# A change to a kernel

A Trainium2 kernel in Tile for eight cores. Each change is traced through the code before it is run; then its result is given, and at the end why.

## The inputs

From the reference program:

~~~python
kernel_name = 'mk_audio_tower_d1_tok_audfeat1024_r4_31e672'
~~~

The reference program's inputs, by name, type and shape, before any split over the cores:

~~~text
x: bfloat16 [32, 375, 80]
L0_tok_W1: bfloat16 [640, 256]
L0_tok_b1: bfloat16 [256]
L0_tok_W2: bfloat16 [256, 256]
L0_tok_b2: bfloat16 [256]
L0_tok_gamma: bfloat16 [256]
L0_tok_beta: bfloat16 [256]
L0_attn_kernel: bfloat16 [3, 16, 256, 64]
L0_attn_WO: bfloat16 [1, 1024, 256]
L0_ffn_shared_up: bfloat16 [1, 256, 1024]
L0_ffn_shared_down: bfloat16 [1, 1024, 256]
L0_ffn_routed_up: bfloat16 [8, 256, 1024]
L0_ffn_routed_down: bfloat16 [8, 1024, 256]
L0_ffn_router_w: bfloat16 [256, 8]
~~~

## The kernel

This version passes the check below.

~~~python
from contextlib import ExitStack
import concourse.bass as bass
import concourse.tile as tile
from concourse import mybir
BF = mybir.dt.bfloat16
F32 = mybir.dt.float32
ACT = mybir.ActivationFunctionType
ALU = mybir.AluOpType
AX = mybir.AxisListType
B, S, H, D = 4, 93, 16, 64
T = B * S
NO = 11
NB = 8 + NO
POOL_COPIES = (0, 1, 2, 5, 8)
SCATTER_AT = {9: (0,), 10: (1,), 11: (2,), 12: (3,), 13: (4,), 14: (5,), 15: (6,), 17: (7,), 19: (8,)}
COPY_AT = {6: (3,), 7: (4,), 9: (6, 5), 11: (8,), 12: (7,), 13: (9,), 15: (10,)}
NS = NB * 64
F16 = mybir.dt.float16
I32 = mybir.dt.int32
TT = 124
EPS = 1e-5
GROUPS = [list(range(8))]
def input_shard_spec():
    return {"x": (("core_a", "core_b", "hbm"), None, None)}
LIMIT = 40.0
def sync_dep(tc, inst, on, kind=mybir.DependencyClass.Sync):
    tc.add_manual_dep(inst.ins, on.ins.name, mybir.DependencyInfo(kind, mybir.DependencyReason.DATA), reason="order")
def kernel(tc, ins, outs):
    nc = tc.nc
    out = outs[0]
    with (
        tc.sbuf_pool(name="w", bufs=1) as wp,
        tc.sbuf_pool(name="s", bufs=1) as sp,
    ):
        es = ExitStack()
        ep = es.enter_context(tc.sbuf_pool(name="e", bufs=1))
        x = ins["x"]
        xs = ep.tile([94, B, 320], BF, name="xs")
        nc.vector.memset(xs[64:94, :, 240:320], 0.0)
        nc.sync.dma_start(out=xs[0:93, :, :], in_=x[:, 0:372, :].rearrange("b (j f) d -> j b (f d)", f=4))
        CH = [(0, 107), (107, 107), (214, 106)]
        w1 = ep.tile([107, 3, 2, 256], BF, name="w1")
        W1 = ins["L0_tok_W1"].rearrange("(h r) n -> r h n", h=2)
        vec = ep.tile([4, 256], BF, name="vec")
        w2 = ep.tile([128, 2, 256], BF, name="w2")
        for c, (o, n) in enumerate(CH):
            (nc.sync if c == 1 else nc.scalar).dma_start(out=w1[0:n, c, :, :], in_=W1[o:o + n])
        nc.scalar.dma_start(out=xs[93:94, :, 0:240], in_=x[:, 372:375, :].rearrange("b f d -> b (f d)").unsqueeze(0))
        nc.sync.dma_start(out=w2[:], in_=ins["L0_tok_W2"].rearrange("(k p) n -> p k n", p=128))
        nc.scalar.preload_act_table_set("natural_log_exp_and_others")
        wqk = ep.tile([128, 2, 2, 1024], BF, name="wqk")
        wqkv = ep.tile([128, 3, 16, 2, 64], BF, name="wqkv")
        wo = wp.tile([128, 8, 256], BF, name="wo")
        rw = wp.tile([128, 2, 8], BF, name="rw")
        up0 = wp.tile([128, 2, 1024], BF, name="up0")
        dn0 = wp.tile([128, 8, 256], BF, name="dn0")
        wr = wp.tile([128, 8, 4096], BF, name="wr")
        for i in range(3):
            nc.sync.dma_start(out=wqkv[:, i].rearrange("p h k d -> p h (k d)"),
                              in_=ins["L0_attn_kernel"][i].rearrange("h (p k) d -> p h (k d)", k=2))
        def late_loads(after):
            wov = ins["L0_attn_WO"][0].rearrange("(d p two) m -> two d p m", two=2, p=8)
            ds = [nc.sync.dma_start(out=wo[t * 64:(t + 1) * 64, :, :], in_=wov[t]) for t in range(2)]
            ds.append(nc.sync.dma_start(out=rw[:], in_=ins["L0_ffn_router_w"].rearrange("(k p) e -> p k e", p=128)))
            for e in range(9):
                us = ins["L0_ffn_shared_up"][0] if e == 0 else ins["L0_ffn_routed_up"][e - 1]
                dd = ins["L0_ffn_shared_down"][0] if e == 0 else ins["L0_ffn_routed_down"][e - 1]
                ds.append(nc.sync.dma_start(out=up0[:] if e == 0 else wr[:, e - 1, 0:2048].rearrange("p (k f) -> p k f", k=2),
                                            in_=us.rearrange("(k p) f -> p k f", p=128)))
                ds.append(nc.sync.dma_start(out=dn0[:] if e == 0 else wr[:, e - 1, 2048:4096].rearrange("p (k m) -> p k m", k=8),
                                            in_=dd.rearrange("(k p) m -> p k m", p=128)))
            for d in ds:
                sync_dep(tc, d, after)
        identf = wp.tile([128, 128], F32, name="identf")
        nc.gpsimd.memset(identf[:], 0.0)
        nc.gpsimd.affine_select(out=identf[:], in_=identf[:], compare_op=ALU.not_equal, fill=1.0, base=0,
                                pattern=[[-1, 128]], channel_multiplier=1)
        for i, nm in enumerate(["L0_tok_b1", "L0_tok_b2", "L0_tok_gamma", "L0_tok_beta"]):
            nc.gpsimd.dma_start(out=vec[i:i + 1, :], in_=ins[nm].rearrange("(a p) -> a p", a=1))
        ident = wp.tile([128, 128], BF, name="ident")
        nc.vector.tensor_copy(ident[:], identf[:])
        ones = wp.tile([128, 128], BF, name="ones")
        nc.vector.memset(ones[:], 1.0)
        onesm = wp.tile([128, 128], BF, name="onesm")
        nc.vector.memset(onesm[:], 1.0 / 256)
        onesf = wp.tile([128, 1], F32, name="onesf")
        nc.vector.memset(onesf[:], 1.0)
        onesff = wp.tile([128, 128], F32, name="onesff")
        nc.vector.memset(onesff[:], 1.0)
        mhalf = wp.tile([128, 2], F32, name="mhalf")
        nc.vector.memset(mhalf[:], -0.5)
        epsc = wp.tile([128, 1], F32, name="epsc")
        nc.vector.memset(epsc[:], EPS)
        seli = wp.tile([32, 4], I32, name="seli")
        nc.gpsimd.iota(seli[:], [[-1, 4]], base=4, channel_multiplier=1)
        sel = wp.tile([32, 4], F32, name="sel")
        nc.vector.tensor_scalar(out=seli[:], in0=seli[:], scalar1=3, scalar2=None, op0=ALU.bitwise_and)
        nc.vector.tensor_scalar(out=sel[:], in0=seli[:], scalar1=0.0, scalar2=0.125, op0=ALU.is_equal, op1=ALU.mult)
        iotaS = wp.tile([128, NS], F16, name="iotaS")
        io8 = wp.tile([128, 8], F32, name="io8")
        io64 = wp.tile([128, 5], F32, name="io64")
        iob = wp.tile([1, NO], F32, name="iob")
        tri = wp.tile([128, 128], BF, name="tri")
        v = ep.tile([93, B, 16, 65], BF, name="v")
        def more_constants():
            nc.gpsimd.memset(v[:, :, :, 64:65], 1.0)
            nc.gpsimd.iota(iotaS[:], [[1, NS]], base=0, channel_multiplier=0, allow_small_or_imprecise_dtypes=True)
            nc.gpsimd.iota(io8[:], [[1, 8]], base=0, channel_multiplier=0, allow_small_or_imprecise_dtypes=True)
            nc.gpsimd.iota(io64[:], [[64, 5]], base=64, channel_multiplier=0, allow_small_or_imprecise_dtypes=True)
            nc.gpsimd.iota(iob[:], [[1, NO]], base=7, channel_multiplier=0, allow_small_or_imprecise_dtypes=True)
            nc.gpsimd.memset(tri[:], 1.0)
            nc.gpsimd.affine_select(out=tri[:], in_=tri[:], compare_op=ALU.is_gt, fill=0.0, base=0,
                                    pattern=[[1, 128]], channel_multiplier=-1)
        more_constants()
        wsq = ep.tile([128, 2], F32, name="wsq")
        junk = ep.tile([128, 2048], BF, name="junk")
        xT = ep.tile([107, 3, B, 94], BF, name="xT")
        hT = ep.tile([128, 2, T], F32, name="hT")
        hhi = sp.tile([128, 2, T], BF, name="hhi")
        hlo = sp.tile([128, 2, T], BF, name="hlo")
        xn = sp.tile([128, 2, T], BF, name="xn")
        with tc.psum_pool(name="p1", bufs=1) as pp:
            pwm = pp.tile([128, 128], F32, name="pwm")
            def warm(n, after=None):
                for _ in range(n):
                    mm = nc.tensor.matmul(pwm[:], ones[:], ones[:], start=True, stop=True)
                    if after is not None:
                        sync_dep(tc, mm, after)
            warm(42)
            for c, (o, n) in enumerate(CH):
                pt = pp.tile([107, B, 94], BF, name="pt", bufs=2)
                for b in range(B):
                    nc.tensor.transpose(pt[0:n, b, :], xs[:, b, o:o + n], ident[0:94, 0:94])
                (nc.vector.tensor_copy if c != 1 else nc.scalar.copy)(xT[0:n, c, :, :], pt[0:n, :, :])
            pv = pp.tile([128, 4, 4], BF, name="pv", tag="sm")
            for m in range(2):
                nc.tensor.transpose(pv[:, m, :], vec[:, m * 128:(m + 1) * 128], ident[0:4, 0:4])
                nc.tensor.transpose(pv[:, 2 + m, :], vec[:, m:256:2], ident[0:4, 0:4])
            vecT = sp.tile([128, 4, 4], F32, name="vecT")
            nc.vector.tensor_copy(vecT[:], pv[:])
            h1f = ep.tile([128, 2, T], F32, name="h1f")
            h1h = ep.tile([128, 2, T], BF, name="h1h")
            h1l = ep.tile([128, 2, T], BF, name="h1l")
            for m in range(2):
                ph = pp.tile([128, T], F32, name="ph", bufs=2)
                i = 0
                for c, (o, n) in enumerate(CH):
                    for hf in range(2):
                        nc.tensor.matmul(ph[:].rearrange("p (b s) -> p b s", b=B),
                                         w1[0:n, c, hf, m * 128:(m + 1) * 128],
                                         xT[0:n, c, :, hf:hf + 93], start=i == 0, stop=i == 5)
                        i += 1
                nc.scalar.activation(h1f[:, m, :], ph[:], ACT.Relu, bias=vecT[:, m, 0:1])
                nc.vector.tensor_copy(h1h[:, m, :], h1f[:, m, :])
                nc.vector.tensor_tensor(h1l[:, m, :], h1f[:, m, :], h1h[:, m, :], ALU.subtract)
            h2 = ep.tile([128, 2, T], F32, name="h2")
            st6 = ep.tile([128, 2, 6], F32, name="st6")
            mv = ep.tile([128, 2, 2], F32, name="mv")
            msm = ep.tile([128, 2], F32, name="msm")
            phs = [pp.tile([128, T], F32, name="ph", bufs=2) for m in range(2)]
            for m in range(2):
                ph = phs[m]
                i = 0
                for src in (h1h, h1l):
                    for k in range(2):
                        mm = nc.tensor.matmul(ph[:], w2[:, k, m:256:2], src[:, k, :], start=i == 0, stop=i == 3)
                        i += 1
                rl = nc.scalar.activation(h2[:, m, :], ph[:], ACT.Relu, bias=vecT[:, 2 + m, 1:2])
                nc.vector.bn_stats(st6[:, m, :], h2[:, m, :])
                nc.vector.bn_aggr(mv[:, m, :], st6[:, m, :])
            nc.vector.tensor_tensor(msm[:], mv[:, :, 0], mv[:, :, 0], ALU.mult)
            nc.vector.tensor_tensor(mv[:, :, 1], mv[:, :, 1], msm[:], ALU.add)
            ps4 = pp.tile([4, 128], F32, name="ps4", tag="sm")
            nc.tensor.transpose(ps4[:], mv[:].rearrange("p a b -> p (a b)"), identf[:])
            mine = ep.tile([4, 128], F32, name="mine")
            mi = nc.vector.tensor_copy(mine[:], ps4[:])
            every = ep.tile([32, 128], F32, name="every")
            with tc.collective(replica_groups=GROUPS, shared_outs=[every[:]], sems=1) as cc:
                (recv,) = cc.sems
                inc = cc.remote_dma_broadcast_einops(every[:], mine[:], remote_sem=recv, repeat="R p f -> S (R p) f")
                cc.wait_inc(recv, inc, acquire=[every[:]])
            for i in range(2):
                for k in range(2):
                    cpy = nc.vector.tensor_copy(wqk[:, i, k, :].rearrange("p (h d) -> p h d", d=64), wqkv[:, i, :, k, :])
                    sync_dep(tc, cpy, mi, mybir.DependencyClass.NoSync)
            for i in range(2):
                sq = nc.scalar.activation(junk[:], wqkv[:, i].rearrange("p h k d -> p (h k d)"), ACT.Square, accum_out=wsq[:, i:i + 1])
                sync_dep(tc, sq, rl, mybir.DependencyClass.NoSync)
            warm(14, after=mi)
            pg = pp.tile([128, 2, 2], F32, name="pg", tag="sm")
            nc.tensor.matmul(pg[:].rearrange("p a b -> p (a b)"), every[:], sel[:], start=True, stop=True)
            g = ep.tile([128, 2, 2], F32, name="g")
            gi = nc.vector.tensor_copy(g[:], pg[:])
            late_loads(gi)
            warm(38, after=gi)
            var = ep.tile([128, 2], F32, name="var")
            ab = ep.tile([128, 2, 2], F32, name="ab")
            nc.vector.tensor_tensor(var[:], g[:, :, 0], g[:, :, 0], ALU.mult)
            nc.vector.tensor_tensor(var[:], g[:, :, 1], var[:], ALU.subtract)
            nc.scalar.activation(var[:], var[:], ACT.Ln, bias=epsc[:])
            nc.scalar.activation(var[:], var[:], ACT.Exp, scale=-0.5)
            nc.vector.tensor_tensor(ab[:, 0, :], var[:], vecT[:, 2:4, 2], ALU.mult)
            nc.vector.tensor_tensor(ab[:, 1, :], g[:, :, 0], ab[:, 0, :], ALU.mult)
            nc.vector.tensor_tensor(ab[:, 1, :], vecT[:, 2:4, 3], ab[:, 1, :], ALU.subtract)
            hsq = ep.tile([128, 2, T], BF, name="hsq")
            for m in range(2):
                nc.vector.tensor_scalar(out=hhi[:, m, :], in0=h2[:, m, :], scalar1=ab[:, 0, m:m + 1], scalar2=ab[:, 1, m:m + 1],
                                        op0=ALU.mult, op1=ALU.add)
            nc.scalar.activation(hsq[:, 0, :], h2[:, 0, :], ACT.Square, scale=ab[:, 0, 0:1], bias=ab[:, 1, 0:1])
            nc.vector.tensor_tensor(hsq[:, 1, :], hhi[:, 1, :], hhi[:, 1, :], ALU.mult)
            for m in range(2):
                if m == 0:
                    nc.scalar.activation(hT[:, m, :], h2[:, m, :], ACT.Identity, scale=ab[:, 0, m:m + 1], bias=ab[:, 1, m:m + 1])
                else:
                    nc.vector.tensor_scalar(out=hT[:, m, :], in0=h2[:, m, :], scalar1=ab[:, 0, m:m + 1], scalar2=ab[:, 1, m:m + 1],
                                            op0=ALU.mult, op1=ALU.add)
                nc.gpsimd.tensor_tensor(hlo[:, m, :], hT[:, m, :], hhi[:, m, :], ALU.subtract)
            pm = pp.tile([128, T], F32, name="pm")
            pq = pp.tile([128, T], F32, name="pq")
            for k in range(2):
                nc.tensor.matmul(pm[:], onesm[:], hhi[:, k, :], start=k == 0, stop=k == 1)
            for k in range(2):
                hq = nc.tensor.matmul(pq[:], onesm[:], hsq[:, k, :], start=k == 0, stop=k == 1)
            warm(34, after=hq)
            msq = ep.tile([128, T], F32, name="msq")
            rstd = ep.tile([128, T], F32, name="rstd")
            rstdb = ep.tile([128, T], BF, name="rstdb")
            cen = ep.tile([128, 2, T], BF, name="cen")
            HV = [slice(0, 186), slice(186, 372)]
            for hs in HV:
                nc.scalar.activation(msq[:, hs], pm[:, hs], ACT.Square)
                nc.vector.tensor_tensor(rstd[:, hs], pq[:, hs], msq[:, hs], ALU.subtract)
                nc.scalar.activation(rstd[:, hs], rstd[:, hs], ACT.Ln, bias=epsc[:])
                nc.scalar.activation(rstdb[:, hs], rstd[:, hs], ACT.Exp, scale=-0.5)
            for m in range(2):
                nc.vector.tensor_tensor(cen[:, m, :], hT[:, m, :], pm[:], ALU.subtract)
            for hs in HV:
                nc.vector.tensor_tensor(xn[:, :, hs], cen[:, :, hs], rstdb[:, hs].unsqueeze(1).broadcast_to([128, 2, 186]), ALU.mult)
        flag = sp.tile([1, 1], I32, name="flag")
        acc = sp.tile([128, 3, 256], F32, name="acc")
        ob = sp.tile([128, 3, 256], BF, name="ob")
        xfb = sp.tile([128, 3, 256], BF, name="xfb")
        xTh = sp.tile([128, 2, T], BF, name="xTh")
        lg = sp.tile([124, 3, 8], F32, name="lg")
        m8 = sp.tile([124, 3, 8], F32, name="m8")
        ix = sp.tile([124, 3, 8], mybir.dt.uint32, name="ix")
        def attn_tiles():
            return (ep.tile([128, 2, 8, T], BF, name="qk"), ep.tile([93, B, 1024], BF, name="an"), ep.tile([128, 8, T], BF, name="attnT"),
                    ep.tile([128, 3, 256], F32, name="xf"), ep.tile([128, 2, T], BF, name="xTl"))
        qk, an, attnT, xf, xTl = attn_tiles()
        with tc.psum_pool(name="p2", bufs=1) as pp:
            def attn_pv(b, q, pT):
                for hv in range(2):
                    po = pp.tile([93, 2, 2, 65], F32, name="po", tag="A", bufs=3)
                    for j in range(2):
                        for par in range(2):
                            jj = q * 4 + hv * 2 + j
                            nc.tensor.matmul(po[:, j, par, :], pT[:, par, hv * 2 + j, :], v[:, b, jj * 2 + par, :], start=True, stop=True)
                    rc = ep.tile([93, 4], F32, name="rc", bufs=2)
                    pf = po[:].rearrange("p a b c -> p (a b) c")
                    nc.vector.reciprocal(rc[:], pf[:, :, 64])
                    h0 = q * 8 + hv * 4
                    nc.vector.tensor_tensor(an[:, b, h0 * 64:h0 * 64 + 256].rearrange("p (h d) -> p h d", d=64), pf[:, :, 0:64],
                                            rc[:].unsqueeze(2).broadcast_to([93, 4, 64]), ALU.mult)
            def attn_tr(b):
                pt = pp.tile([128, 8, 94], BF, name="pt", tag="x", bufs=1)
                for p in range(8):
                    nc.tensor.transpose(pt[:, p, 0:93], an[:, b, p * 128:(p + 1) * 128], ident[0:93, 0:93])
                nc.scalar.copy(attnT[:, :, b * S:(b + 1) * S], pt[:, :, 0:93])
            m2s, r2s, phs2 = {}, {}, {}
            def ln2_mm(t):
                ts = slice(t * TT, (t + 1) * TT)
                ph = phs2[t] = pp.tile([124, 256], F32, name="ph", tag="A", bufs=3)
                for src in (hhi, hlo):
                    for m in range(2):
                        nc.tensor.matmul(ph[:, m:256:2], src[:, m, ts], ident[:], start=src is hhi and m == 0, stop=False)
                for p in range(8):
                    nc.tensor.matmul(ph[:], attnT[:, p, ts], wo[:, p, :], start=False, stop=p == 7)
            def ln2_stats(t):
                s6 = ep.tile([124, 6], F32, name="s6", bufs=2)
                m2 = m2s[t] = ep.tile([124, 2], F32, name="m2", bufs=3)
                r2 = r2s[t] = ep.tile([124, 1], F32, name="r2", bufs=3)
                nc.vector.bn_stats(s6[:], phs2[t][:])
                nc.vector.bn_aggr(m2[:], s6[:])
                nc.vector.tensor_scalar(out=r2[:], in0=m2[:, 1:2], scalar1=EPS, scalar2=None, op0=ALU.add)
                nc.gpsimd.tensor_tensor(r2[:], r2[:], mhalf[0:124, 0:1], ALU.pow)
            def ln2_xf(t):
                nc.vector.tensor_scalar(out=xf[0:124, t, :], in0=phs2[t][:], scalar1=m2s[t][:, 0:1], scalar2=r2s[t][:],
                                        op0=ALU.subtract, op1=ALU.mult)
                nc.scalar.copy(acc[0:124, t, :], phs2[t][:])
                nc.gpsimd.tensor_tensor(acc[0:124, t, :], acc[0:124, t, :], xf[0:124, t, :], ALU.add)
            def ln2_tr(t):
                ts = slice(t * TT, (t + 1) * TT)
                px = pp.tile([128, 2, TT], F32, name="px", tag="x", bufs=1)
                for k in range(2):
                    nc.tensor.transpose(px[:, k, :], xf[0:124, t, k * 128:(k + 1) * 128], identf[0:124, 0:124])
                nc.scalar.copy(xTh[:, :, ts], px[:])
                nc.vector.tensor_tensor(xTl[:, :, ts], px[:], xTh[:, :, ts], ALU.subtract)
                nc.scalar.copy(xfb[0:124, t, :], xf[0:124, t, :])
            def ln2_lg(t):
                ts = slice(t * TT, (t + 1) * TT)
                pl = pp.tile([124, 8], F32, name="pl", tag="A", bufs=3)
                i = 0
                for src in (xTh, xTl):
                    for k in range(2):
                        nc.tensor.matmul(pl[:], src[:, k, ts], rw[:, k, :], start=i == 0, stop=i == 3)
                        i += 1
                nc.vector.tensor_copy(lg[:, t, :], pl[:])
                nc.vector.max(m8[:, t, :], lg[:, t, :])
                nc.vector.max_index(ix[:, t, :], m8[:, t, :], lg[:, t, :])
            def project_qk():
                for j in range(8):
                    for i in range(2):
                        pq = pp.tile([128, T], F32, name="pq", tag="A", bufs=3)
                        for k in range(2):
                            nc.tensor.matmul(pq[:], wqk[:, i, k, j * 128:(j + 1) * 128], xn[:, k, :], start=k == 0, stop=k == 1)
                        (nc.vector.tensor_copy if i else nc.scalar.copy)(qk[:, i, j, :], pq[:])
            project_qk()
            def v_half(b, j):
                pq = pp.tile([93, 512], F32, name="pvv", tag="A", bufs=3)
                for k in range(2):
                    nc.tensor.matmul(pq[:], xn[:, k, b * S:(b + 1) * S], wqkv[:, 2, 8 * j:8 * j + 8, k, :], start=k == 0, stop=k == 1)
                (nc.vector.tensor_copy if j else nc.scalar.copy)(v[:, b, 8 * j:8 * j + 8, 0:64], pq[:].rearrange("p (h d) -> p h d", d=64))
            lastexp = [None]
            scl = ep.tile([128, 1], F32, name="scl")
            def scores(b, q):
                bs = slice(b * S, (b + 1) * S)
                ps = pp.tile([93, 2, 512], F32, name="ps", bufs=2)
                for j in range(4):
                    for par in range(2):
                        rs = slice(par * 64, par * 64 + 64)
                        nc.tensor.matmul(ps[:, par, j * 93:j * 93 + 93], qk[rs, 1, q * 4 + j, bs], qk[rs, 0, q * 4 + j, bs],
                                         start=True, stop=True)
                pT = ep.tile([93, 2, 4, 93], BF, name="pT", bufs=3)
                lastexp[0] = nc.scalar.activation(pT[:].rearrange("p a b c -> p a (b c)"), ps[:, :, 0:372], ACT.Exp, scale=scl[0:93, :])
                return pT
            pw = pp.tile([128, 2], F32, name="pw", tag="x", bufs=1)
            nc.tensor.matmul(pw[:], onesff[:], wsq[:], start=True, stop=True)
            nrm = ep.tile([128, 2], F32, name="nrm")
            nc.vector.tensor_copy(nrm[:], pw[:])
            nc.vector.tensor_tensor(nrm[:, 0:1], nrm[:, 0:1], nrm[:, 1:2], ALU.mult)
            nc.vector.tensor_scalar(out=scl[:], in0=nrm[:, 0:1], scalar1=(LIMIT * 256 / 1.05) ** 2, scalar2=1.0 / 65536,
                                    op0=ALU.is_le, op1=ALU.mult)
            nc.vector.tensor_scalar(out=flag[:], in0=nrm[0:1, 0:1], scalar1=(LIMIT * 256 / 1.05) ** 2, scalar2=None, op0=ALU.is_gt)
            fl = nc.values_load(flag[0:1, 0:1], min_val=0, max_val=1, skip_runtime_bounds_check_because="the comparison writes 0 or 1")
            pTs = {}
            for i in range(8):
                b, q = i // 2, i % 2
                pTs[i] = scores(b, q)
                v_half(b, q)
                if i in (3, 5, 7):
                    attn_tr(b - 1)
                if 1 <= i < 7:
                    attn_pv((i - 1) // 2, (i - 1) % 2, pTs.pop(i - 1))
            pre = nc.scalar.preload_act_table_set("gelu_and_others")
            sync_dep(tc, pre, lastexp[0], mybir.DependencyClass.NoSync)
            with tc.manual_schedule(engines={mybir.EngineType.PE, mybir.EngineType.Activation, mybir.EngineType.DVE, mybir.EngineType.Pool}):
                def fill(n):
                    pf = pp.tile([93, 2, 512], F32, name="ps", bufs=2)
                    for _ in range(n):
                        nc.tensor.matmul(pf[:, 0, 0:128], ones[:, 0:93], ones[:], start=True, stop=True)
                attn_pv(3, 0, pTs.pop(6))
                attn_pv(3, 1, pTs.pop(7))
                ln2_mm(0)
                ln2_stats(0)
                attn_tr(3)
                ln2_mm(1)
                ln2_stats(1)
                ln2_xf(0)
                ln2_mm(2)
                ln2_tr(0)
                ln2_stats(2)
                ln2_xf(1)
                fill(6)
                ln2_lg(0)
                ln2_tr(1)
                ln2_xf(2)
                fill(6)
                ln2_lg(1)
                ln2_tr(2)
                fill(10)
                ln2_lg(2)
        es.close()
        ep = es.enter_context(tc.sbuf_pool(name="f", bufs=1))
        nc.gpsimd.memset(ob[96:128, :, :], 0.0)
        with tc.psum_pool(name="p4", bufs=1) as pp:
            es2 = ExitStack()
            ET = mybir.EngineType
            es2.enter_context(tc.manual_schedule(engines={ET.PE, ET.Activation, ET.DVE, ET.Pool}))
            gs = ep.tile([128, 8, T], BF, name="gs")
            def shared_up(f):
                pu = pp.tile([128, 512], F32, name="pu", tag="u", bufs=2)
                for k in range(2):
                    nc.tensor.matmul(pu[:, 0:T], up0[:, k, f * 128:(f + 1) * 128], xTh[:, k, :], start=k == 0, stop=k == 1)
                nc.scalar.activation(gs[:, f, :], pu[:, 0:T], ACT.Gelu)
            for f in range(4):
                shared_up(f)
            ixf = ep.tile([124, 3, 2], F32, name="ixf")
            nc.vector.tensor_copy(ixf[:], ix[:, :, 0:2])
            oh = ep.tile([124, 3, 2, 8], F32, name="oh")
            nc.vector.tensor_tensor(oh[:], io8[0:124, :].unsqueeze(1).unsqueeze(1).broadcast_to([124, 3, 2, 8]),
                                    ixf[:].unsqueeze(3).broadcast_to([124, 3, 2, 8]), ALU.is_equal)
            mk = ep.tile([124, 3, 8], BF, name="mk")
            nc.vector.tensor_tensor(mk[:], oh[:, :, 0, :], oh[:, :, 1, :], ALU.add)
            pc = pp.tile([128, 8], F32, name="pc", tag="d", bufs=2)
            for t in range(3):
                nc.tensor.matmul(pc[:], ones[0:124, :], mk[:, t, :], start=t == 0, stop=t == 2)
            pq = pp.tile([124, 3, 8], F32, name="pq", tag="d", bufs=2)
            nc.tensor.matmul(pq[:], tri[0:124, 0:124], mk[:], start=True, stop=False)
            nc.tensor.matmul(pq[:, 1, :], ones[0:124, 0:124], mk[:, 0, :], start=False, stop=False)
            nc.tensor.matmul(pq[:, 2, :], ones[0:124, 0:124], mk[:, 0, :], start=False, stop=False)
            nc.tensor.matmul(pq[:, 2, :], ones[0:124, 0:124], mk[:, 1, :], start=False, stop=True)
            for f in range(4, 8):
                shared_up(f)
            cmp = ep.tile([128, 8, 5], F32, name="cmp")
            nc.vector.tensor_tensor(cmp[:], pc[:].unsqueeze(2).broadcast_to([128, 8, 5]),
                                    io64[:].unsqueeze(1).broadcast_to([128, 8, 5]), ALU.is_gt)
            nb = ep.tile([128, 8], F32, name="nb")
            nc.vector.tensor_reduce(nb[:], cmp[:], AX.X, ALU.add)
            ni = ep.tile([128, 8], F32, name="ni")
            en = ep.tile([128, 8], F32, name="en")
            nc.vector.tensor_tensor_scan(en[:], onesf[:].broadcast_to([128, 8]), nb[:], 7.0, ALU.mult, ALU.add)
            nc.vector.tensor_tensor(ni[:], nb[:], io8[:], ALU.add)
            st = ep.tile([128, 8], F32, name="st")
            nc.vector.tensor_tensor(st[:], en[:], ni[:], ALU.subtract)
            sb = ep.tile([124, 3, 8], F32, name="sb")
            nc.vector.scalar_tensor_tensor(out=sb[:], in0=pq[:], scalar=64.0,
                                           in1=st[0:124, :].unsqueeze(1).broadcast_to([124, 3, 8]), op0=ALU.is_ge, op1=ALU.mult)
            nc.vector.tensor_tensor(sb[:], sb[:], io8[0:124, :].unsqueeze(1).broadcast_to([124, 3, 8]), ALU.add)
            nc.vector.scalar_tensor_tensor(out=sb[:], in0=sb[:], scalar=64.0, in1=pq[:], op0=ALU.mult, op1=ALU.add)
            nc.vector.tensor_tensor(oh[:], oh[:], sb[:].unsqueeze(2).broadcast_to([124, 3, 2, 8]), ALU.mult)
            sl = ep.tile([124, 3, 2], F32, name="sl")
            nc.vector.tensor_reduce(sl[:], oh[:], AX.X, ALU.add)
            pa = [pp.tile([124, 256], F32, name=f"pa{t}", tag="o", bufs=3) for t in range(3)]
            for t in range(3):
                for f in range(8):
                    nc.tensor.matmul(pa[t][:], gs[:, f, t * TT:(t + 1) * TT], dn0[:, f, :], start=f == 0, stop=False)
            G = ep.tile([124, 3, NS], BF, name="G")
            xg = ep.tile([128, 2, NS], BF, name="xg")
            PARTS = [(0, 256, 256), (256, 256, 256), (512, 704, 352)]
            def one_hot(part, t):
                o, n, _ = PARTS[part]
                ga = ep.tile([124, 704], BF, name="ga", bufs=2)
                gb = ep.tile([124, 704], BF, name="gb", bufs=2)
                nc.vector.tensor_scalar(out=ga[:, 0:n], in0=iotaS[0:124, o:o + n], scalar1=sl[:, t, 0:1], scalar2=None, op0=ALU.is_equal)
                nc.vector.tensor_scalar(out=gb[:, 0:n], in0=iotaS[0:124, o:o + n], scalar1=sl[:, t, 1:2], scalar2=None, op0=ALU.is_equal)
                nc.vector.tensor_tensor(G[:, t, o:o + n], ga[:, 0:n], gb[:, 0:n], ALU.add)
            def gather(o, n, w):
                for oc in range(o, o + n, w):
                    for m in range(2):
                        pg = pp.tile([128, 512], F32, name="pg", tag="d", bufs=2)
                        for t in range(3):
                            nc.tensor.matmul(pg[:, 0:w], xfb[0:124, t, m * 128:(m + 1) * 128], G[:, t, oc:oc + w], start=t == 0, stop=t == 2)
                        (nc.vector.tensor_copy if m else nc.scalar.copy)(xg[:, m, oc:oc + w], pg[:, 0:w])
            for part in range(2):
                for t in range(3):
                    one_hot(part, t)
                gather(*PARTS[part])
            ce = ep.tile([1, NO, 8], F32, name="ce")
            nc.vector.tensor_tensor(ce[:], iob[:].unsqueeze(2).broadcast_to([1, NO, 8]),
                                    en[0:1, :].unsqueeze(1).broadcast_to([1, NO, 8]), ALU.is_ge)
            be = ep.tile([1, NO], F32, name="be")
            nc.vector.tensor_reduce(be[:], ce[:], AX.X, ALU.add)
            bi = ep.tile([1, NO], I32, name="bi")
            nc.vector.tensor_scalar(out=bi[:], in0=be[:], scalar1=7.0, scalar2=None, op0=ALU.min)
            ex = ep.tile([124, 3, 8], F32, name="ex")
            dn_ = ep.tile([124, 3, 8], F32, name="dn_")
            sm = ep.tile([124, 3], F32, name="sm")
            gt = ep.tile([124, 3, 2], F32, name="gt")
            nc.vector.tensor_tensor(ex[:], m8[:], m8[:, :, 0:1].broadcast_to([124, 3, 8]), ALU.subtract)
            nc.scalar.activation(ex[:], ex[:], ACT.Tanh, scale=0.5)
            ab2 = ep.tile([124, 3, 2], F32, name="ab2")
            def gate_lines_setup():
                nc.vector.tensor_scalar(out=dn_[:], in0=ex[:], scalar1=-1.0, scalar2=1.0, op0=ALU.mult, op1=ALU.add)
                nc.vector.reciprocal(dn_[:], dn_[:])
                nc.vector.scalar_tensor_tensor(out=ex[:], in0=ex[:], scalar=1.0, in1=dn_[:], op0=ALU.add, op1=ALU.mult)
                nc.vector.tensor_reduce(sm[:], ex[:], AX.X, ALU.add)
                nc.vector.reciprocal(sm[:], sm[:])
                nc.vector.tensor_tensor(gt[:], ex[:, :, 0:2], sm[:].unsqueeze(2).broadcast_to([124, 3, 2]), ALU.mult)
                dl = ep.tile([124, 3, 2], F32, name="dl")
                nc.vector.tensor_tensor(dl[:, :, 0], sl[:, :, 1], sl[:, :, 0], ALU.subtract)
                nc.vector.tensor_tensor(dl[:, :, 1], gt[:, :, 1], gt[:, :, 0], ALU.subtract)
                nc.vector.reciprocal(dl[:, :, 0], dl[:, :, 0])
                nc.vector.tensor_tensor(ab2[:, :, 0], dl[:, :, 0], dl[:, :, 1], ALU.mult)
                nc.vector.tensor_tensor(ab2[:, :, 1], ab2[:, :, 0], sl[:, :, 0], ALU.mult)
                nc.vector.tensor_tensor(ab2[:, :, 1], gt[:, :, 0], ab2[:, :, 1], ALU.subtract)
            Gg = ep.tile([124, 3, NS], BF, name="Gg")
            def gate_lines(i):
                o, n = ((0, 512), (512, 704))[i // 3]
                t = i % 3
                li = ep.tile([124, 704], BF, name="li", bufs=2)
                nc.scalar.activation(li[:, 0:n], iotaS[0:124, o:o + n], ACT.Identity, scale=ab2[:, t, 0:1], bias=ab2[:, t, 1:2])
                nc.vector.tensor_tensor(Gg[:, t, o:o + n], li[:, 0:n], G[:, t, o:o + n], ALU.mult)
            wbs = {}
            def copy_weights(o):
                onp = o in POOL_COPIES
                et, eng = (ET.Pool, nc.gpsimd) if onp else (ET.DVE, nc.vector)
                wc = ep.tile([128, 4096], BF, name="wcp" if onp else "wcv", bufs=3)
                _, (ev,) = nc.values_load_multi_w_load_instructions(
                    bi[0:1, o:o + 1], engines=[et], min_val=0, max_val=7,
                    skip_runtime_bounds_check_because="the value was clamped to 7 and counts from 0")
                eng.tensor_copy(wc[:], wr[:, ev, :])
                wbs[o] = wc
            g1s, yTs = {}, {}
            def weights(b):
                return wr[:, b, :] if b < 8 else wbs[b - 8][:]
            def block_up(b):
                wb = weights(b)
                pu = pp.tile([128, 8, 64], F32, name="pub", tag="u", bufs=2)
                for f in range(8):
                    for k in range(2):
                        nc.tensor.matmul(pu[:, f, :], wb[:, k * 1024 + f * 128:k * 1024 + (f + 1) * 128], xg[:, k, b * 64:b * 64 + 64],
                                         start=k == 0, stop=k == 1)
                g1s[b] = ep.tile([128, 8, 64], BF, name="g1", bufs=3)
                nc.scalar.activation(g1s[b][:], pu[:], ACT.Gelu)
            def block_down(b):
                wb = weights(b)
                pd = pp.tile([128, 2, 64], F32, name="pd", tag="d", bufs=2)
                for m in range(2):
                    for f in range(8):
                        nc.tensor.matmul(pd[:, m, :], wb[:, 2048 + f * 256 + m * 128:2048 + f * 256 + (m + 1) * 128], g1s[b][:, f, :],
                                         start=f == 0, stop=f == 7)
                if b % 2 == 0:
                    yTs[b // 2] = ep.tile([128, 2, 128], BF, name="yT", bufs=6)
                nc.vector.tensor_copy(yTs[b // 2][:, :, b % 2 * 64:b % 2 * 64 + 64], pd[:])
            def scatter(i):
                n = min(128, NS - i * 128)
                pt = pp.tile([128, 5, 128], BF, name="pt", tag="x", bufs=1)
                for t in range(3):
                    nc.tensor.transpose(pt[0:n, t, 0:TT], Gg[:, t, i * 128:i * 128 + n], ident[0:124, 0:124])
                for m in range(2):
                    nc.tensor.transpose(pt[0:n, 3 + m, :], yTs[i][:, m, 0:n], ident[:])
                ST = ep.tile([128, 3, TT], BF, name="ST", bufs=3)
                nc.scalar.copy(ST[0:n], pt[0:n, 0:3, 0:TT])
                y = ep.tile([128, 2, 128], BF, name="y", bufs=3)
                nc.vector.tensor_copy(y[0:n], pt[0:n, 3:5, :])
                return ST, y
            def combine(i, STy):
                ST, y = STy
                n = min(128, NS - i * 128)
                for t in range(3):
                    nc.tensor.matmul(pa[t][:], ST[0:n, t, :], y[0:n].rearrange("p a b -> p (a b)"), start=False, stop=i == 9)
            for o in POOL_COPIES[0:3]:
                copy_weights(o)
            ys = {}
            for b in range(NB + 1):
                if b < NB:
                    block_up(b)
                if b == 5:
                    gather(*PARTS[2])
                if b >= 1:
                    block_down(b - 1)
                if b < 3:
                    one_hot(2, b)
                if b == 3:
                    gate_lines_setup()
                for i in list(ys):
                    combine(i, ys.pop(i))
                for i in SCATTER_AT.get(b, ()):
                    ys[i] = scatter(i)
                if 5 <= b < 11:
                    gate_lines(b - 5)
                for o in COPY_AT.get(b, ()):
                    copy_weights(o)
            ys[9] = scatter(9)
            for i in (8, 9):
                combine(i, ys.pop(i))
            for t in range(3):
                nc.vector.tensor_tensor(ob[0:124, t, :], pa[t][:], acc[0:124, t, :], ALU.add)
            es2.close()
        es.close()
        with tc.If(fl > 0):
            ep = es.enter_context(tc.sbuf_pool(name="z", bufs=1))
            with tc.psum_pool(name="pz", bufs=1) as pp:
                wqk = ep.tile([128, 2, 2, 1024], BF, name="wqk")
                wqkv = ep.tile([128, 3, 16, 2, 64], BF, name="wqkv")
                v = ep.tile([93, B, 16, 65], BF, name="v")
                nc.vector.memset(v[:, :, :, 64:65], 1.0)
                qk, an, attnT, xf, xTl = attn_tiles()
                for i in range(3):
                    nc.sync.dma_start(out=wqkv[:, i].rearrange("p h k d -> p h (k d)"),
                                      in_=ins["L0_attn_kernel"][i].rearrange("h (p k) d -> p h (k d)", k=2))
                for i in range(2):
                    for k in range(2):
                        nc.vector.tensor_copy(wqk[:, i, k, :].rearrange("p (h d) -> p h d", d=64), wqkv[:, i, :, k, :])
                project_qk()
                for b in range(B):
                    bs = slice(b * S, (b + 1) * S)
                    for q in range(2):
                        v_half(b, q)
                    for q in range(2):
                        ps = pp.tile([93, 2, 512], F32, name="ps", bufs=2)
                        mx = ep.tile([93, 2, 4], F32, name="mx")
                        pe = ep.tile([93, 2, 4, 93], BF, name="pe")
                        for j in range(4):
                            for par in range(2):
                                rs = slice(par * 64, par * 64 + 64)
                                nc.tensor.matmul(ps[:, par, j * 93:j * 93 + 93], qk[rs, 0, q * 4 + j, bs], qk[rs, 1, q * 4 + j, bs],
                                                 start=True, stop=True)
                        nc.vector.tensor_reduce(mx[:], ps[:, :, 0:372].rearrange("p a (b c) -> p a b c", c=93), AX.X, ALU.max)
                        nc.vector.tensor_scalar(out=mx[:], in0=mx[:], scalar1=-1.0 / 65536, scalar2=None, op0=ALU.mult)
                        for par in range(2):
                            for j in range(4):
                                nc.scalar.activation(pe[:, par, j, :], ps[:, par, j * 93:j * 93 + 93], ACT.Exp, scale=1.0 / 65536,
                                                     bias=mx[:, par, j:j + 1])
                        pt = pp.tile([93, 8, 94], BF, name="fpt", tag="x", bufs=1)
                        pT = ep.tile([93, 2, 4, 93], BF, name="pT", bufs=2)
                        for par in range(2):
                            for j in range(4):
                                nc.tensor.transpose(pt[:, par * 4 + j, 0:93], pe[:, par, j, :], ident[0:93, 0:93])
                        for par in range(2):
                            nc.vector.tensor_copy(pT[:, par, :, :], pt[:, par * 4:par * 4 + 4, 0:93])
                        attn_pv(b, q, pT)
                    attn_tr(b)
                for t in range(3):
                    ln2_mm(t)
                    ln2_stats(t)
                    ln2_xf(t)
                    ln2_tr(t)
                    ln2_lg(t)
                ixf = ep.tile([124, 3, 2], F32, name="ixf")
                nc.vector.tensor_copy(ixf[:], ix[:, :, 0:2])
                oh = ep.tile([124, 3, 2, 8], F32, name="oh")
                nc.vector.tensor_tensor(oh[:], io8[0:124, :].unsqueeze(1).unsqueeze(1).broadcast_to([124, 3, 2, 8]),
                                        ixf[:].unsqueeze(3).broadcast_to([124, 3, 2, 8]), ALU.is_equal)
                gd = ep.tile([124, 3, 8], F32, name="gd")
                ex = ep.tile([124, 3, 8], F32, name="ex")
                sm = ep.tile([124, 3], F32, name="sm")
                nc.vector.tensor_tensor(gd[:], oh[:, :, 0, :], oh[:, :, 1, :], ALU.add)
                nc.vector.tensor_tensor(ex[:], lg[:], m8[:, :, 0:1].broadcast_to([124, 3, 8]), ALU.subtract)
                nc.scalar.activation(ex[:], ex[:], ACT.Exp)
                nc.vector.tensor_reduce(sm[:], ex[:], AX.X, ALU.add)
                nc.vector.reciprocal(sm[:], sm[:])
                nc.vector.tensor_tensor(gd[:], gd[:], ex[:], ALU.mult)
                nc.vector.tensor_tensor(gd[:], gd[:], sm[:].unsqueeze(2).broadcast_to([124, 3, 8]), ALU.mult)
                for e in range(9):
                    wu = up0[:].rearrange("p k f -> p (k f)") if e == 0 else wr[:, e - 1, 0:2048]
                    wd = dn0[:].rearrange("p f m -> p (f m)") if e == 0 else wr[:, e - 1, 2048:4096]
                    g1 = ep.tile([128, 8, T], BF, name="g1", bufs=2)
                    for f in range(8):
                        pu = pp.tile([128, 2, 512], F32, name="ps", bufs=2)
                        for k in range(2):
                            nc.tensor.matmul(pu[:, 0, 0:T], wu[:, k * 1024 + f * 128:k * 1024 + (f + 1) * 128], xTh[:, k, :],
                                             start=k == 0, stop=k == 1)
                        nc.scalar.activation(g1[:, f, :], pu[:, 0, 0:T], ACT.Gelu)
                    for t in range(3):
                        pd = pp.tile([124, 256], F32, name="pd", tag="A", bufs=3)
                        for f in range(8):
                            nc.tensor.matmul(pd[:], g1[:, f, t * TT:(t + 1) * TT], wd[:, f * 256:(f + 1) * 256], start=f == 0, stop=f == 7)
                        if e == 0:
                            nc.vector.tensor_tensor(acc[0:124, t, :], pd[:], acc[0:124, t, :], ALU.add)
                        else:
                            nc.vector.scalar_tensor_tensor(out=(ob if e == 8 else acc)[0:124, t, :], in0=pd[:], scalar=gd[:, t, e - 1:e],
                                                           in1=acc[0:124, t, :], op0=ALU.mult, op1=ALU.add)
            es.close()
        allo = sp.tile([128, 8, 768], BF, name="allo")
        with tc.collective(replica_groups=GROUPS, shared_outs=[allo[:]], sems=1) as cc:
            (recv,) = cc.sems
            inc = cc.remote_dma_broadcast_einops(allo[:], ob[:].rearrange("p a b -> p (a b)"), remote_sem=recv, repeat="R p f -> S p R f")
            cc.wait_inc(recv, inc, acquire=[allo[:]])
        ov = out.rearrange("b s d -> (b s) d").rearrange("(r i p) d -> p r i d", p=124, i=3)
        nc.sync.dma_start(out=ov[:, 0:4], in_=allo[0:124, 0:4, :].rearrange("p r (i d) -> p r i d", i=3))
        nc.scalar.dma_start(out=ov[:, 4:8], in_=allo[0:124, 4:8, :].rearrange("p r (i d) -> p r i d", i=3))
~~~

## The check

Each version is built for the chip and then run in the instruction-level simulator with its race detector on. The run must end, and the outputs must be finite and agree with the reference within bounds. A version can fail by a data race, a semaphore race, a deadlock, NaN or inf, wrong values, a read of memory that it has not written, or a refusal by the build. The simulator fills memory that was never written with NaN and refuses most reads of bytes that still belong to an earlier tile. Tile gives a tile its slot at its first write; tiles of one tag take their slots in the order in which the code first writes them, while other ready work may be reordered; a deadlock over slots is found when the kernel is built. The race detector takes semaphore waits and drains, with what follows from them, as order. Queue order serves between TensorE's matmuls and transposes, except in the row-tile case below; on another engine it does not order a compute instruction's write after an earlier compute instruction's read, whatever the distance. It also counts as data races, when nothing orders them, two engines on one PSUM bank and 32-partition quadrant, reads included; two matmuls from different row tiles of one tiling mode into one bank and quadrant; and two Pool instructions in which different Q7 cores both read or both write the same 16 partitions, the cores being counted from each operand's start partition. A wait on an engine's compute instruction covers its earlier compute instructions. Most reads of SBUF or PSUM bytes last written under another tensor's name are refused, padding included.

## Change 1, to the kernel above

~~~diff
--- before.py
+++ after.py
@@ -12,7 +12,7 @@
 NO = 11
 NB = 8 + NO
 POOL_COPIES = (0, 1, 2, 5, 8)
-SCATTER_AT = {9: (0,), 10: (1,), 11: (2,), 12: (3,), 13: (4,), 14: (5,), 15: (6,), 17: (7,), 19: (8,)}
+SCATTER_AT = {10: (0,), 11: (1,), 12: (2,), 13: (3,), 14: (4,), 15: (5,), 16: (6,), 17: (7,), 19: (8,)}
 COPY_AT = {6: (3,), 7: (4,), 9: (6, 5), 11: (8,), 12: (7,), 13: (9,), 15: (10,)}
 NS = NB * 64
 F16 = mybir.dt.float16
@@ -45,7 +45,9 @@
         w2 = ep.tile([128, 2, 256], BF, name="w2")
         for c, (o, n) in enumerate(CH):
             (nc.sync if c == 1 else nc.scalar).dma_start(out=w1[0:n, c, :, :], in_=W1[o:o + n])
-        nc.scalar.dma_start(out=xs[93:94, :, 0:240], in_=x[:, 372:375, :].rearrange("b f d -> b (f d)").unsqueeze(0))
+        nc.sync.dma_start(out=xs[93:94, :, 0:240], in_=x[:, 372:375, :].rearrange("b f d -> b (f d)").unsqueeze(0))
+        for i, nm in enumerate(["L0_tok_b1", "L0_tok_b2", "L0_tok_gamma", "L0_tok_beta"]):
+            (nc.scalar if i < 2 else nc.sync).dma_start(out=vec[i:i + 1, :], in_=ins[nm].rearrange("(a p) -> a p", a=1))
         nc.sync.dma_start(out=w2[:], in_=ins["L0_tok_W2"].rearrange("(k p) n -> p k n", p=128))
         nc.scalar.preload_act_table_set("natural_log_exp_and_others")
         wqk = ep.tile([128, 2, 2, 1024], BF, name="wqk")
@@ -75,8 +77,6 @@
         nc.gpsimd.memset(identf[:], 0.0)
         nc.gpsimd.affine_select(out=identf[:], in_=identf[:], compare_op=ALU.not_equal, fill=1.0, base=0,
                                 pattern=[[-1, 128]], channel_multiplier=1)
-        for i, nm in enumerate(["L0_tok_b1", "L0_tok_b2", "L0_tok_gamma", "L0_tok_beta"]):
-            nc.gpsimd.dma_start(out=vec[i:i + 1, :], in_=ins[nm].rearrange("(a p) -> a p", a=1))
         ident = wp.tile([128, 128], BF, name="ident")
         nc.vector.tensor_copy(ident[:], identf[:])
         ones = wp.tile([128, 128], BF, name="ones")
@@ -344,10 +344,12 @@
             nc.vector.tensor_scalar(out=flag[:], in0=nrm[0:1, 0:1], scalar1=(LIMIT * 256 / 1.05) ** 2, scalar2=None, op0=ALU.is_gt)
             fl = nc.values_load(flag[0:1, 0:1], min_val=0, max_val=1, skip_runtime_bounds_check_because="the comparison writes 0 or 1")
             pTs = {}
+            v_half(0, 0)
             for i in range(8):
                 b, q = i // 2, i % 2
                 pTs[i] = scores(b, q)
-                v_half(b, q)
+                if i < 7:
+                    v_half((i + 1) // 2, (i + 1) % 2)
                 if i in (3, 5, 7):
                     attn_tr(b - 1)
                 if 1 <= i < 7:
@@ -358,7 +360,7 @@
                 def fill(n):
                     pf = pp.tile([93, 2, 512], F32, name="ps", bufs=2)
                     for _ in range(n):
-                        nc.tensor.matmul(pf[:, 0, 0:128], ones[:, 0:93], ones[:], start=True, stop=True)
+                        nc.tensor.matmul(pf[:, 0, :], ones[:, 0:93], wqk[:, 0, 0, 0:512], start=True, stop=True)
                 attn_pv(3, 0, pTs.pop(6))
                 attn_pv(3, 1, pTs.pop(7))
                 ln2_mm(0)
@@ -368,17 +370,20 @@
                 ln2_stats(1)
                 ln2_xf(0)
                 ln2_mm(2)
-                ln2_tr(0)
                 ln2_stats(2)
                 ln2_xf(1)
-                fill(6)
+                fill(3)
+                ln2_tr(0)
+                fill(1)
+                ln2_xf(2)
                 ln2_lg(0)
+                fill(2)
                 ln2_tr(1)
-                ln2_xf(2)
-                fill(6)
+                fill(1)
                 ln2_lg(1)
+                fill(2)
                 ln2_tr(2)
-                fill(10)
+                fill(2)
                 ln2_lg(2)
         es.close()
         ep = es.enter_context(tc.sbuf_pool(name="f", bufs=1))
@@ -437,25 +442,24 @@
                     nc.tensor.matmul(pa[t][:], gs[:, f, t * TT:(t + 1) * TT], dn0[:, f, :], start=f == 0, stop=False)
             G = ep.tile([124, 3, NS], BF, name="G")
             xg = ep.tile([128, 2, NS], BF, name="xg")
-            PARTS = [(0, 256, 256), (256, 256, 256), (512, 704, 352)]
+            PARTS = [(0, 256), (256, 256), (512, 704)]
             def one_hot(part, t):
-                o, n, _ = PARTS[part]
+                o, n = PARTS[part]
                 ga = ep.tile([124, 704], BF, name="ga", bufs=2)
                 gb = ep.tile([124, 704], BF, name="gb", bufs=2)
                 nc.vector.tensor_scalar(out=ga[:, 0:n], in0=iotaS[0:124, o:o + n], scalar1=sl[:, t, 0:1], scalar2=None, op0=ALU.is_equal)
                 nc.vector.tensor_scalar(out=gb[:, 0:n], in0=iotaS[0:124, o:o + n], scalar1=sl[:, t, 1:2], scalar2=None, op0=ALU.is_equal)
                 nc.vector.tensor_tensor(G[:, t, o:o + n], ga[:, 0:n], gb[:, 0:n], ALU.add)
-            def gather(o, n, w):
-                for oc in range(o, o + n, w):
-                    for m in range(2):
-                        pg = pp.tile([128, 512], F32, name="pg", tag="d", bufs=2)
-                        for t in range(3):
-                            nc.tensor.matmul(pg[:, 0:w], xfb[0:124, t, m * 128:(m + 1) * 128], G[:, t, oc:oc + w], start=t == 0, stop=t == 2)
-                        (nc.vector.tensor_copy if m else nc.scalar.copy)(xg[:, m, oc:oc + w], pg[:, 0:w])
+            def gather(oc, w):
+                for m in range(2):
+                    pg = pp.tile([128, 512], F32, name="pg", tag="d", bufs=2)
+                    for t in range(3):
+                        nc.tensor.matmul(pg[:, 0:w], xfb[0:124, t, m * 128:(m + 1) * 128], G[:, t, oc:oc + w], start=t == 0, stop=t == 2)
+                    (nc.vector.tensor_copy if m else nc.scalar.copy)(xg[:, m, oc:oc + w], pg[:, 0:w])
             for part in range(2):
                 for t in range(3):
                     one_hot(part, t)
-                gather(*PARTS[part])
+            gather(0, 256)
             ce = ep.tile([1, NO, 8], F32, name="ce")
             nc.vector.tensor_tensor(ce[:], iob[:].unsqueeze(2).broadcast_to([1, NO, 8]),
                                     en[0:1, :].unsqueeze(1).broadcast_to([1, NO, 8]), ALU.is_ge)
@@ -470,13 +474,15 @@
             nc.vector.tensor_tensor(ex[:], m8[:], m8[:, :, 0:1].broadcast_to([124, 3, 8]), ALU.subtract)
             nc.scalar.activation(ex[:], ex[:], ACT.Tanh, scale=0.5)
             ab2 = ep.tile([124, 3, 2], F32, name="ab2")
-            def gate_lines_setup():
+            def gates_a():
                 nc.vector.tensor_scalar(out=dn_[:], in0=ex[:], scalar1=-1.0, scalar2=1.0, op0=ALU.mult, op1=ALU.add)
                 nc.vector.reciprocal(dn_[:], dn_[:])
                 nc.vector.scalar_tensor_tensor(out=ex[:], in0=ex[:], scalar=1.0, in1=dn_[:], op0=ALU.add, op1=ALU.mult)
+            def gates_b():
                 nc.vector.tensor_reduce(sm[:], ex[:], AX.X, ALU.add)
                 nc.vector.reciprocal(sm[:], sm[:])
                 nc.vector.tensor_tensor(gt[:], ex[:, :, 0:2], sm[:].unsqueeze(2).broadcast_to([124, 3, 2]), ALU.mult)
+            def gates_c():
                 dl = ep.tile([124, 3, 2], F32, name="dl")
                 nc.vector.tensor_tensor(dl[:, :, 0], sl[:, :, 1], sl[:, :, 0], ALU.subtract)
                 nc.vector.tensor_tensor(dl[:, :, 1], gt[:, :, 1], gt[:, :, 0], ALU.subtract)
@@ -523,18 +529,23 @@
                 if b % 2 == 0:
                     yTs[b // 2] = ep.tile([128, 2, 128], BF, name="yT", bufs=6)
                 nc.vector.tensor_copy(yTs[b // 2][:, :, b % 2 * 64:b % 2 * 64 + 64], pd[:])
-            def scatter(i):
+            def scatter_g(i, pt):
                 n = min(128, NS - i * 128)
-                pt = pp.tile([128, 5, 128], BF, name="pt", tag="x", bufs=1)
                 for t in range(3):
                     nc.tensor.transpose(pt[0:n, t, 0:TT], Gg[:, t, i * 128:i * 128 + n], ident[0:124, 0:124])
+                ST = ep.tile([128, 3, TT], BF, name="ST", bufs=3)
+                nc.scalar.copy(ST[0:n], pt[0:n, 0:3, 0:TT])
+                return ST
+            def scatter_y(i, pt):
+                n = min(128, NS - i * 128)
                 for m in range(2):
                     nc.tensor.transpose(pt[0:n, 3 + m, :], yTs[i][:, m, 0:n], ident[:])
-                ST = ep.tile([128, 3, TT], BF, name="ST", bufs=3)
-                nc.scalar.copy(ST[0:n], pt[0:n, 0:3, 0:TT])
                 y = ep.tile([128, 2, 128], BF, name="y", bufs=3)
                 nc.vector.tensor_copy(y[0:n], pt[0:n, 3:5, :])
-                return ST, y
+                return y
+            def scatter(i):
+                pt = pp.tile([128, 5, 128], BF, name="pt", tag="x", bufs=1)
+                return scatter_g(i, pt), scatter_y(i, pt)
             def combine(i, STy):
                 ST, y = STy
                 n = min(128, NS - i * 128)
@@ -546,25 +557,29 @@
             for b in range(NB + 1):
                 if b < NB:
                     block_up(b)
-                if b == 5:
-                    gather(*PARTS[2])
+                if b == 1:
+                    gather(256, 256)
+                if b in (5, 7):
+                    gather(512 + (b - 5) * 176, 352)
                 if b >= 1:
                     block_down(b - 1)
                 if b < 3:
                     one_hot(2, b)
-                if b == 3:
-                    gate_lines_setup()
+                if 3 <= b < 6:
+                    (gates_a, gates_b, gates_c)[b - 3]()
                 for i in list(ys):
                     combine(i, ys.pop(i))
+                if b == NB - 1:
+                    pt9 = pp.tile([128, 5, 128], BF, name="pt9", tag="x", bufs=1)
+                    st9 = scatter_g(9, pt9)
                 for i in SCATTER_AT.get(b, ()):
                     ys[i] = scatter(i)
-                if 5 <= b < 11:
-                    gate_lines(b - 5)
+                if 6 <= b < 12:
+                    gate_lines(b - 6)
                 for o in COPY_AT.get(b, ()):
                     copy_weights(o)
-            ys[9] = scatter(9)
-            for i in (8, 9):
-                combine(i, ys.pop(i))
+            combine(8, ys.pop(8))
+            combine(9, (st9, scatter_y(9, pt9)))
             for t in range(3):
                 nc.vector.tensor_tensor(ob[0:124, t, :], pa[t][:], acc[0:124, t, :], ALU.add)
             es2.close()
~~~

### Trace

**Step 1. Hunks in the diff's order.**
- `SCATTER_AT`: scatters 0 to 6 each move to a later trip; 7 stays at 17 and 8 at 19. Tag `x` in pool p4.
- Load hunk: the row `xs[93:94]` moves to the sync queue; the four `vec` rows move from gpsimd to scalar and sync.
- `v_half` runs one step ahead of `scores`; tag `A`, tile `v`.
- `fill` streams 512 columns of `wqk`; tag `ps`.
- The ln2 tail is reordered; tags `x`, `A`, `ps`.
- `PARTS` and `gather` are reshaped: columns 256:512 at b=1, 512:864 at b=5, 864:1216 at b=7; tag `d`, tile `xg`.
- Gate setup is split into three functions on trips 3, 4, 5; `gate_lines` moves to trips 6 to 11.
- `scatter` is split into `scatter_g` and `scatter_y`. A new `pt9` under tag `x` opens at b=NB-1 and is finished after the loop.

**Step 2. Loads.** Does row 93 of `xs` still have every byte written? The memset covers partitions 64 to 93 at columns 240:320, and the moved DMA writes `xs[93:94, :, 0:240]`. The transposes read `xs[:, b, o:o + n]` with a last column of 319, so the row is complete. The 0:93 DMA overlaps the memset, but it is traced after it, and Tile tracks that write-after-write.
All four `vec` rows are written by plain copies with no cast, which SP and ACT may issue. They precede the `pv` transposes in code. Closed.

**Step 3. `v_half` ahead.** `v_half(0, 0)` runs before the loop. At i=0 half (0,1) is made, at i=3 half (2,0), at i=6 half (3,1), and at i=7 none. The eight halves are each made once. `attn_pv` for i-1 runs at i, so at i=1 it reads halves of batch 0 whose heads 0 to 7 came from `v_half(0, 0)`. The constant column 64 of `v` comes from `more_constants`.
Tag `A` has three slots. Each `pvv` is released by one copy and each `po` by the reciprocal and multiply, all on other engines and traced before the next user. No tile is held across another's first write beyond three. Closed.

**Step 4. `fill`.** Are the operands legal? The stationary operand is [128, 93] bf16 and the moving one is `wqk[:, 0, 0, 0:512]`, [128, 512] bf16. The output is `pf[:, 0, :]`, 512 fp32, one 2 KiB bank. `wqk` was written by the four `cpy` copies, and pool `e` closes only after this block. The later `wqk = ep.tile(...)` in the `If` rebinds the name after the last `fill` call. The `ps` slots carry no reader after the fills. Closed.

**Step 5. ln2 tail.** Tag `A` receives, in order, ph0, ph1, ph2, pl0, pl1, pl2. pl0 needs ph0 free, and `ln2_xf(0)` with its ACT copy precedes. pl1 needs ph1, released by `ln2_xf(1)`, before `fill(3)`. pl2 needs ph2, released by `ln2_xf(2)`, before `ln2_lg(0)`.
Tag `x` has one slot: px0, px1, px2 are each read out by a scalar copy and a vector subtract inside `ln2_tr`, before the next. `ln2_tr(2)` follows `ln2_xf(2)`. Each `ln2_lg(t)` follows its `ln2_tr(t)`. No PSUM total changes: ps 4, A 3, x 1 banks. Closed.

**Step 6. Gathers.** `512 + (b - 5) * 176` gives 512 at b=5 and 864 at b=7, width 352 each, reaching 1216 = NS. Is each column written before use? Block 4 (columns 256:320) is read at trip 4, written at trip 1. Block 8 (512:576) is read at trip 8, written at trip 5. Block 13 (832:896) straddles both pieces and is read at trip 13, after trip 7. The masks for part 2 are finished at trip 2. At trip 1 tag `d` takes pg, pg, pd, each emptied by an ACT or DVE copy issued before a later user needs it. Closed.

**Step 7. Gates and lines.** `gates_a`, `gates_b`, `gates_c` run at trips 3, 4, 5 and write `ex`, then `sm` and `gt`, then `ab2`. `gate_lines(0)` at trip 6 reads `ab2` afterwards. Lines 0 to 2 (columns 0:512) end at trip 8; scatter 0 reads them at trip 10. Lines 3 to 5 end at trip 11; scatter 4, from column 512, is at trip 14. Ordered.

**Step 8. `yT` slots.** There are six. `yTs[6]` is first written at trip 13 and needs `yTs[0]`, last read by scatter 0 at trip 10. `yTs[7]` at trip 15 needs scatter 1, trip 11. `yTs[9]` at trip 19 needs `yTs[3]`, read at trip 13. Scatter 6 at trip 16 reads blocks 12 and 13, done by trip 14. Closed.

**Step 9. Tag `x` at the end.** NB is 19 and the loop runs b = 0 to 19. Does every `x` tile end before the next begins?
- First trips: b=10, `scatter(0)` writes `pt`, then ACT copies `pt[0:n, 0:3, 0:TT]` and DVE copies `pt[0:n, 3:5, :]`. The slot frees before b=11.
- Middle: b=17, scatter 7, same shape, freed.
- b=18: `if b == NB - 1:` holds, so `pt9 = pp.tile([128, 5, 128], BF, name="pt9", tag="x", bufs=1)`, and `scatter_g(9, pt9)` makes the first write. `pt9` takes the only `x` slot.
- b=19: `SCATTER_AT` gives `(8,)`. `scatter(8)` opens a new `pt` with `tag="x", bufs=1`, and its first transpose needs the slot.
- After the loop: `combine(9, (st9, scatter_y(9, pt9)))` transposes into `pt9[0:n, 3 + m, :]` and DVE reads it. Only then is `pt9` finished.

Could another slot serve? The p4 banks are u 2, d 2, o 3, x 1, all eight, and the tag states `bufs=1`. Could `scatter_y(9, pt9)` overtake? The block is under `manual_schedule` with `ET.PE` and `ET.DVE`, so TensorE takes the transposes of `scatter(8)` first. Those wait for the release of `pt9`, and the release waits for accesses queued behind them, including transposes on the same TensorE order. The cycle closes with no data-dependent condition.

**Step 10. Rest of the tail.** n for i=9 is 64, and `yTs[9]` half 0 is written by `block_down(18)` at trip 19. `combine(9, ...)` carries the stop flag. Shapes and values there are sound, but they are never reached.

**Step 11. Forecast.** One fault stands: at trip 19 the single `x` slot is held by `pt9`, whose last users come after the tile that asks for the slot. It holds on every schedule, and slot deadlocks are found when the kernel is built, ahead of any simulated run. The other moves close. Expect a deadlock over slots.

Verdict before the run: it deadlocks (chance of passing: 3 in 100).

### Result

The version deadlocked.

~~~text
concourse.bass_interp.DeadlockException: Deadlock detected!
Tile pt_2085 (needed by I-2086, InstMatmult from kernel.py::535) is waiting for a slot of tag 'x' of pool 'p4' (bufs=1); all of that tag's slots are held by pt9_2060.
If the tiles on a line above must be live at the same time, raise bufs= for their tag or give some of them another tag.
Core 0, ins I-2087, InstMatmult from kernel.py::535 deadlocked waiting for instruction I-2086, InstMatmult from kernel.py::535 to start in instruction I-2087
Core 0, ins I-2088, InstMatmult from kernel.py::535 deadlocked waiting for instruction I-2087, InstMatmult from kernel.py::535 to start in instruction I-2088
Core 0, ins I-2090, InstTensorCopy from kernel.py::537 deadlocked waiting for instruction I-2086, InstMatmult from kernel.py::535 to complete in instruction I-2090
Core 0, ins I-2090, InstTensorCopy from kernel.py::537 deadlocked waiting for instruction I-2088, InstMatmult from kernel.py::535 to complete in instruction I-2090
Core 0, ins I-2091, InstMatmult from kernel.py::542 deadlocked waiting for instruction I-2090, InstTensorCopy from kernel.py::537 to complete in instruction I-2091
Core 0, ins I-2091, InstMatmult from kernel.py::542 deadlocked waiting for instruction I-2086, InstMatmult from kernel.py::535 to start in instruction I-2091
Core 0, ins I-2091, InstMatmult from kernel.py::542 deadlocked waiting for instruction I-2088, InstMatmult from kernel.py::535 to start in instruction I-2091
Core 0, ins I-2091, InstMatmult from kernel.py::542 deadlocked waiting for instruction I-2087, InstMatmu
~~~

## Trying a fix

Step 9 found it: in the message `pt_2085` is `scatter(8)`'s tile at trip 19, `pt9_2060` the holder of p4's one `x` slot. The repair needs another bank for `pt9`; tag `u` has two, and `block_up(18)` makes its last request before trip 18's `pt9`.

~~~diff
--- before.py
+++ after.py
@@ -571,5 +571,5 @@
                     combine(i, ys.pop(i))
                 if b == NB - 1:
-                    pt9 = pp.tile([128, 5, 128], BF, name="pt9", tag="x", bufs=1)
+                    pt9 = pp.tile([128, 5, 128], BF, name="pt9", tag="u", bufs=2)
                     st9 = scatter_g(9, pt9)
                 for i in SCATTER_AT.get(b, ()):
~~~

`pt9` takes the slot of block 17's `pub`, whose Gelu precedes it, and no `u` tile follows, so `pt9` may stay open past `scatter(8)`. Its 1280 bytes fit the 2 KiB bank; the total stays at eight. `ST` has three slots, enough for the order 7, 9, 8, and `y` three, enough for 7, 8, 9. The risk left is a fault elsewhere that the build deadlock hid, in the reordered ln2 tail or the moved loads; none shows in the code. Chance of passing: 90 in 100.

The patched version passed the check.

The patched version passed, so the slot cycle is gone and no second fault showed behind it; it was not run on a chip. The patch cures the fault: the early `scatter_g(9, pt9)` stays, with no order added beyond the reuse of a `u` slot that `block_up` has finished with. Nothing of the change is given up. A pass of the whole does not prove each moved hunk alone.

## Why change 1 failed

The rule that decides is in the code (`bufs=1`) and the message: a tag with one slot cannot hold two live tiles. Before the change `scatter` opened, filled and read out each `pt` in one call, and `scatter(9)` came whole after `scatter(8)`, so no `x` tile of p4 was open when the next one asked for the slot.

On a chip. The build stops while the instructions are being ordered, so no program exists and nothing reaches a chip.

The trace in hindsight. The forecast was right. Step 9 decided it: it put the first write of `pt9` at b=18, `scatter(8)` at b=19 and the second half of `pt9` after the loop, and it followed the PE order to the cycle.

Recounted: the bank count of step 9 (x 1, u 2, d 2 and o 3 make eight), the n of 64 for i=9 in step 10 and the `yT` reuse trips of step 8 hold.

The other closings, among them the moved loads, `v_half`, `fill`, the ln2 tail and the gathers, stand unchanged in the patched version, so the check accepts them there.

To carry over. When one use of a tile from a tag with `bufs=1` is split so that its second half comes later in the code, list every tile of that tag first written in between, and check that the earlier tile's last access comes before it on the engines whose order is fixed.
